# A change to a kernel

A Trainium2 kernel in raw Bass. Each change is traced through the code before it is run; then its result is given, and at the end why.

## The inputs

From the reference program:

~~~python
kernel_name = 'mk_decoder_postln_d2_seqx_r8_2ffb65'
~~~

The reference program's inputs, by name, type and shape:

~~~text
x: float32 [2, 256, 512]
ctx_4096: float32 [2, 512, 512]
mask_1x1xSxS2_ff0: float32 [1, 1, 256, 512]
L0_attn_wq: float32 [4096, 512]
L0_attn_wk: float32 [1024, 512]
L0_attn_wv: float32 [1024, 512]
L0_attn_wo: float32 [512, 4096]
L0_xattn_x1_scale: float32 [1]
L0_xattn_x1_zp: float32 [1]
L0_xattn_x2_scale: float32 [1]
L0_xattn_x2_zp: float32 [1]
L0_ffn_W_res: float32 [16, 512]
L0_ffn_W_pre: float32 [4, 512]
L0_ffn_W_post: float32 [4, 512]
L0_ffn_H_res_base: float32 [4, 4]
L0_ffn_H_pre_base: float32 [4]
L0_ffn_H_post_base: float32 [4]
L0_ffn_gate: float32 [1]
L0_ffn_W_branch: float32 [128, 128]
L1_attn_Wq: float32 [4096, 512]
L1_attn_Wk: float32 [1024, 512]
L1_attn_Wv: float32 [1024, 512]
L1_attn_Wo: float32 [512, 4096]
L1_attn_Wg: float32 [4096, 512]
L1_attn_Win: float32 [32, 512]
L1_attn_dt_bias: float32 [32]
L1_attn_A_log_bias: float32 [32]
L1_attn_gnorm_w: float32 [128]
L1_xattn_Wq: float32 [4096, 512]
L1_xattn_Wk: float32 [1024, 512]
L1_xattn_Wv: float32 [1024, 512]
L1_xattn_Wo: float32 [512, 4096]
L1_xattn_q_norm_w: float32 [128]
L1_xattn_k_norm_w: float32 [128]
L1_ffn_weight: float32 [512, 512]
L1_ffn_bias: float32 [512]
L1_ffn_lora_A: float32 [3, 16, 512]
L1_ffn_lora_B: float32 [3, 512, 16]
L1_ffn_lora_start_indices: int32 [4]
~~~

## The kernel

This version passes the check below. Parts that the changes do not touch are left out, as marked.

~~~python
from contextlib import ExitStack
import math
import concourse.bass as bass
from concourse import mybir
F32 = mybir.dt.float32
F32R = mybir.dt.float32r
BF16 = mybir.dt.bfloat16
I32 = mybir.dt.int32
ALU = mybir.AluOpType
ACT = mybir.ActivationFunctionType
AX = mybir.AxisListType
P = 128
B, L, D = 2, 256, 512
T = B * L
NT = T // P
KC = D // P
C = 512
CT = C // P
HD = 128
NG, GH = 8, 4
STEPS = GH * B
# ... lines 22 to 25 left out
SINK_BLOCK = 10
TAU = 0.1
STREAMS = 4
LORA, RANK = 3, 16
ROUND = 12582912.0
def decoder_kernel(nc, a, out):
    sems = {}
    with ExitStack() as ctx:
# ... lines 34 to 37 left out
        def over(name, shape, host, skip=0):
            return nc.alloc_sbuf_tensor_at(name, shape, F32R, offset=address[host] + skip)
        def sem(name):
            if name not in sems:
                sems[name] = ctx.enter_context(nc.semaphore(name))
            return sems[name]
        def due(value):
            return not isinstance(value, int) or value > 0
        x = sb("x", [P, NT, D])
        xT = sb("xT", [P, KC, T])
        wq = [sb(f"wq{i}", [P, KC, GH * HD]) for i in range(2)]
        wkv = [sb(f"wkv{i}", [P, KC, 2 * HD]) for i in range(2)]
        wo = [sb(f"wo{i}", [P, GH, D]) for i in range(2)]
        wg = [sb(f"wg{i}", [P, KC, GH * HD]) for i in range(2)]
# ... lines 52 to 54 left out
        attT = [sb(f"attT{i}", [P, GH, T]) for i in range(2)]
# ... lines 56 to 59 left out
        ident = sb("ident", [P, P])
# ... lines 61 to 70 left out
        half = sb("half", [P, NT])
        bank = [ctx.enter_context(nc.psum_tensor(f"bank{i}", [P, 512], F32)) for i in range(8)]
        q2 = sb("q2", [P, B * CT, D])
# ... lines 74 to 76 left out
        gate = sb("gate", [P, 4])
# ... lines 78 to 88 left out
        cols = sb("cols", [P, 10, NG * GH])
        gc = [sb(f"gc{i}", [P, 10, GH]) for i in range(2)]
        win = sb("win", [P, KC, NG * GH])
        hvec = sb("hvec", [NG * GH, 6])
        lower = sb("lower", [P, P])
        ones = sb("ones", [P, P])
        dvec = sb("dvec", [P, 4])
        yss = [sb(f"yss{i}", [P, 3, GH]) for i in range(2)]
        amask = sb("amask", [P, 2, C])
# ... lines 98 to 101 left out
        low = sb("low", [64, T])
# ... lines 103 to 105 left out
        sig = [sb(f"sig{i}", [P, GH * HD]) for i in range(2)]
        ysq = sb("ysq", [P, 2, GH * HD], BF16)
        def groups(engine, body, count=NG):
            for g in range(2):
                body(g, g)
            with engine.Fori(1, count // 2) as i:
                for p in range(2):
                    body(2 * i + p, p)
        def piped_groups(engine, body):
            for g in range(2):
                body(g, g, False)
            with engine.Fori(1, NG // 2 - 1) as i:
                for p in range(2):
                    body(2 * i + p, p, False)
            for g in range(NG - 2, NG):
                body(g, g % 2, g == NG - 1)
# ... lines 122 to 146 left out
        def product(eng, dst, lhs, rhs, start, stop):
            (a_high, a_low), (b_high, b_low) = lhs, rhs
            eng.matmul(dst, a_high, b_high, start=start, stop=False)
            eng.matmul(dst, a_low, b_high, start=False, stop=False)
            return eng.matmul(dst, a_high, b_low, start=False, stop=stop)
        def split(pool, high, low, t, ready):
            one = ones[:, 0:1].broadcast_to([P, t.shape[2]])
            for c in range(t.shape[1]):
                last = pool.tensor_tensor(high[:, c, :], t[:, c, :], one, ALU.mult)
            last.then_inc(sem("split"), 1)
            pool.wait_ge(sem("split"), ready - 1)
            for c in range(t.shape[1]):
                last = pool.tensor_tensor(low[:, c, :], t[:, c, :], high[:, c, :].bitcast(F32), ALU.subtract)
            last.then_inc(sem("split"), 1)
        def project_split(eng, dst, w, cols, rhs, done):
            for c in range(KC):
                last = product(eng, dst, (w[0][:, c, cols], w[1][:, c, cols]), (rhs[0][c][:, :], rhs[1][c][:, :]),
                               c == 0, c == KC - 1)
            last.then_inc(sem(done), 1)
        def out_split(eng, l, dst, t, heads, w):
            cols = slice(t * P, (t + 1) * P)
            for h in heads:
                last = product(eng, dst[:, :], (att_high[:, h, cols], att_low[:, h, cols]),
                               (w[0][:, h, :], w[1][:, h, :]), h == 0, h == GH - 1)
            if heads[-1] == GH - 1:
                last.then_inc(sem(f"{l}_out"), 1)
        def project(eng, dst, w, cols, rhs, done=None):
            for c in range(KC):
                last = eng.matmul(dst, w[:, c, cols], rhs[:, c, :], start=(c == 0), stop=(c == KC - 1))
            if done:
                last.then_inc(sem(done), 1)
        def out_mm(eng, l, p, dst, t, heads, cnt=None):
            for h in heads:
                last = eng.matmul(dst[:, :], attT[p][:, h, t * P:(t + 1) * P], wo[p][:, h, :],
                                  start=(h == 0), stop=(h == GH - 1))
            if heads[-1] == GH - 1:
                last.then_inc(sem(f"{l}_out"), 1)
# ... lines 184 to 189 left out
        def load_group(sp, l, g, p, extra=(), before=()):
            for name, per in before:
                sp.wait_ge(sem(name), per * (NG - 1 + g))
            for name, dst, src, used, per in (("wkv", wkv, a[f"{l}_wkv"], "kvdone", 1),
                                              ("wq", wq, a[f"{l}_wq"], "proj", 5), *extra,
                                              ("wo", wo, a[f"{l}_wo"], "out", 4)):
                if due(per * (g - 1)):
                    sp.wait_ge(sem(f"{l}_{used}"), per * (g - 1))
                sp.dma_start(dst[p][:, :, :], src[bass.ds(g, 1)].rearrange("a p c n -> (a p) c n"))\
                  .then_inc(sem(f"{l}_{name}{p}"), 16)
        att_high = over("att_high", [P, GH, T], "attT0")
        att_low = over("att_low", [P, GH, T], "attT1")
        wq_high = [over(f"wq_high{i}", [P, KC, GH * HD], f"wg{i}") for i in range(2)]
        wq_low = [over(f"wq_low{i}", [P, KC, GH * HD], f"wq{i}") for i in range(2)]
        wo_low = [over(f"wo_low{i}", [P, GH, D], f"wo{i}") for i in range(2)]
        l0_wo_high = over("l0_wo_high", [P, GH, D], "wg1")
        l0_wk = [over(f"l0_wk{i}", [P, KC, HD], f"kT{i}", T * 4) for i in range(2)]
        l0_xT = ([over(f"l0_xT_high{c}", [P, T], host, at) for c, (host, at) in
# ... lines 208 to 214 left out
        L0_SPLIT = 46
        def l0_tensor(pe):
# ... lines 217 to 219 left out
                pe.wait_ge(sem("split"), l0_wk_ready(n))
# ... lines 221 to 223 left out
            def value(n, p):
# ... lines 225 to 227 left out
                for t in range(NT):
                    for c in range(KC):
                        last = pe.matmul(bank[2][:, t * P:(t + 1) * P], xT[:, c, t * P:(t + 1) * P],
                                         wkv[p][:, c, HD:2 * HD], start=(c == 0), stop=(c == KC - 1))
# ... lines 232 to 238 stand in the diff
                    pe.wait_ge(sem("l0_unproj"), 5 * n + h)
                project_split(pe, bank[(h + 1) % 2][:, :], (wq_high[0], wq_low[p]),
                              slice(h * HD, (h + 1) * HD), l0_xT, "l0_proj")
            def body(g, p, last):
# ... lines 243 to 257 left out
                def turn_probs(s):
# ... lines 259 to 262 left out
                    src = prob[s % 2][:, 0, :]
                    for at in (0, P, 2 * P):
                        done = pe.transpose(dst[:, at:at + P], src[:, at:at + P], ident[:, :])
# ... lines 266 to 272 left out
                        pe.wait_ge(sem("att_low"), 8 * g + s - 1)
# ... lines 274 to 308 left out
                pe.wait_ge(sem("split"), l0_wo_ready(g, last))
                pe.wait_ge(sem("l0_scaled"), 8 * g + 8)
                pe.wait_ge(sem("att_low"), 8 * g + 6)
# ... lines 312 to 314 left out
                pe.wait_ge(sem("att_low"), 8 * g + 8)
                out_split(pe, "l0", bank[3], 0, [3], w)
                out_split(pe, "l0", bank[4], 1, [3], w)
# ... lines 318 to 324 stand in the diff
                query(0, 0, h)
            pe.wait_ge(sem("ld_const"), 6 * 16)
            piped_groups(nc.tensor, body)
        def l0_scalar(act):
            def value(n, p):
                act.wait_ge(sem("l0_kvdone"), n + 1)
# ... lines 331 to 334 left out
            def body(g, p, last):
                def exps(s):
# ... lines 337 to 339 left out
                    for n, (at, to) in enumerate(((0, P), (P, 3 * P))):
                        done = act.activation(prob[s % 2][:, 0, at:to], logit[s % 2][:, 0, at:to], ACT.Exp,
# ... lines 342 to 367 left out
                    act.wait_ge(sem("l0_out"), 4 * g)
# ... lines 369 to 383 left out
                pair(turned, 3)
# ... lines 385 to 394 stand in the diff
                rope_psum_copies(act, "l0", 0, h + 1, bank[(h + 1) % 2])
            piped_groups(nc.scalar, body)
        def l0_gpsimd(pool):
            def split_keys(n, p, ready):
                if due(8 * (n - p) + 16):
                    pool.wait_ge(sem(f"l0_wkv{p}"), 8 * (n - p) + 16)
                if due(5 * (n - 1) + 1):
                    pool.wait_ge(sem("l0_proj"), 5 * (n - 1) + 1)
                split(pool, l0_wk[0], l0_wk[1], wkv[p][:, :, 0:HD], ready)
            def body(g, p, last):
# ... lines 405 to 409 left out
                        pool.wait_ge(sem("l0_proj"), 5 * n)
# ... lines 411 to 414 left out
                    pool.wait_ge(sem("l0_out"), 4 * g)
# ... lines 416 to 431 left out
        def l0_vector(dve):
            def body(g, p, last):
# ... lines 434 to 452 left out
                def rest(s):
                    h, b = s // B, s % B
                    dve.wait_ge(sem("l0_headed"), 8 * g + s + 1)
                    at = (slice(None), h, slice(b * L, (b + 1) * L))
                    dve.tensor_tensor(att_low[at], bank[7 if s % 2 == 0 else 2][:, 0:L],
                                      att_high[at].bitcast(F32), ALU.subtract).then_inc(sem("att_low"), 1)
# ... lines 459 to 494 left out
                quantise(3)
# ... lines 496 to 508 stand in the diff
                rope_sum(dve, "l0", 0, h + 1, qT[0][:, h, :])
# ... lines 510 to 512 left out
            dve.tensor_scalar(gate[:, 1:2], gate[:, 0:1], -1.0, 80.0, ALU.mult, ALU.min).then_inc(sem("quant"), 1)
            piped_groups(nc.vector, body)
        TURN_BANKS = [5, 6, 7, 2]
        def ln_vector(dve, n, after=None):
# ... lines 517 to 531 left out
            pool.wait_ge(sem("half"), 1)
# ... lines 533 to 539 left out
                last.then_inc(sem("ln_turn"), 1)
        def ln_split(dve, n):
            for t in range(NT):
                dve.wait_ge(sem("ln_xT"), NT * n + t + 1)
# ... lines 544 to 550 stand in the diff
                dst = xT[:, :, t * P:(t + 1) * P] if high is None else high[:, :, t * P:(t + 1) * P]
                act.activation(dst,
                               bank[TURN_BANKS[t]][:, :].rearrange("p (c t) -> p c t", c=KC), ACT.Copy)\
                   .then_inc(sem("ln_xT"), 1)
        def fake_quant(eng, t, k, done, seen=0):
            s, z, r = quant[:, 2 * k:2 * k + 1], quant[:, 2 * k + 1:2 * k + 2], quant[:, 4 + k:5 + k]
            src, dst = t if isinstance(t, tuple) else (t, t)
# ... lines 558 to 564 left out
        def cross_vector(dve):
            q1 = attT[0]
            for t in range(NT):
                dve.wait_ge(sem("ln_xT"), t + 1)
                cols = slice(t * P, (t + 1) * P)
# ... lines 570 to 586 left out
                pe.wait_ge(sem("ln_xT"), NT * 1 + t + 1)
# ... lines 588 to 606 left out
        def step(dve, ins):
            tally[0] += 1
            ins.then_inc(sem("vector_step"), 1)
            dve.wait_ge(sem("vector_step"), tally[0])
# ... lines 611 to 712 left out
        def sink_rounds(eng, who, r0, n, h4=None, over_rows=None, over_cols=None):
# ... lines 714 to 766 left out
        def row(k):
            return qT[k // 4][0:NG * GH, k % 4, :]
# ... lines 769 to 771 left out
        def decay(b, blk):
# ... lines 773 to 792 stand in the diff
            act.activation(row(4), row(2), ACT.Ln).then_inc(sem("dt_scalar"), 1)
            act.wait_ge(sem("dt_vector"), 3)
            for b in range(B):
                last = act.activation(row(7)[:, b * L:b * L + P], row(6)[:, b * L:b * L + P], ACT.Exp, scale=-1.0,
# ... lines 797 to 809 stand in the diff
            dve.wait_ge(sem("dt_vector"), 2)
            step(dve, dve.scalar_tensor_tensor(row(3), row(2), -1.0, row(1), ALU.add, ALU.subtract))
            step(dve, dve.scalar_tensor_tensor(row(3), row(0), 0.0, row(3), ALU.max, ALU.subtract))
            dve.wait_ge(sem("dt_scalar"), 3)
# ... lines 814 to 820 left out
            dve.wait_ge(sem("dt_scalar"), 4)
            for b in range(B):
# ... lines 823 to 828 stand in the diff
                    sp.wait_ge(sem("l1_dexp"), 2 * (g - 1))
                src = a["g_rows"][bass.ds(GH * g, GH), b * L:(b + 1) * L]
                sp.dma_start(grow(b, p), src.unsqueeze(0).broadcast_to([P, GH, L])).then_inc(sem(f"l1_rows{b}{p}"), 16)
        def l1_tensor(pe):
            def body(g, p):
                turn = 8 * (g - p) + 16
# ... lines 835 to 841 stand in the diff
                    else:
# ... lines 843 to 850 stand in the diff
                        if due(6 * g + 3 * (b - 1) + n + 1):
# ... lines 852 to 855 left out
                def outputs(b):
                    pe.wait_ge(sem("l1_v"), g + 1)
                    for c in range(2):
                        n = 2 * b + c
                        pe.wait_ge(sem("l1_w"), 6 * g + 3 * b + (1 if c == 0 else 3))
                        if due(4 * g + n - 1):
                            pe.wait_ge(sem("l1_z"), 4 * g + n - 1)
                        for h in range(GH):
                            hs = slice(h * P, (h + 1) * P)
                            last = pe.matmul(bank[6 + c][:, hs], decay(b, c)[:, hs], v[p][:, 2 * b, :],
                                             start=True, stop=(c == 0))
                            if c:
                                last = pe.matmul(bank[6 + c][:, hs], decay(b, 2)[:, hs], v[p][:, 2 * b + 1, :],
                                                 start=False, stop=True)
# ... lines 870 to 900 stand in the diff
# ... lines 901 to 907 left out
# ... lines 908 to 927 stand in the diff
                        act.wait_ge(sem("l1_y"), 4 * (g - 1) + 2 * b + 2)
# ... lines 929 to 931 left out
                    act.activation(decay(b, 2), decay(b, 2), ACT.Exp).then_inc(sem("l1_dexp"), 1)
                def sigmoid(t):
                    s = sig[t % 2]
                    act.wait_ge(sem("l1_gclamp"), 4 * g + t + 1)
# ... lines 936 to 942 stand in the diff
                    act.activation(s[:, :], s[:, :], ACT.Exp, scale=-1.0).then_inc(sem("l1_sig"), 1)
                def squares(n):
                    act.wait_ge(sem("l1_y"), 4 * g + n + 1)
                    if due(4 * g + n - 1):
                        act.wait_ge(sem("l1_yrms"), 4 * g + n - 1)
                    for h in range(GH):
                        last = act.activation(ysq[:, n % 2, h * P:(h + 1) * P], bank[6 + n % 2][:, h * P:(h + 1) * P],
                                              ACT.Square, accum_out=yss[n % 2][:, 0, h:h + 1])
# ... lines 951 to 957 stand in the diff
                act.wait_ge(sem("l1_kvdone"), g + 1)
                if due(4 * (g - 1)):
                    act.wait_ge(sem("l1_y"), 4 * (g - 1))
                act.activation(v[p][:, 0:NT, :].rearrange("p a b -> p (a b)"), bank[2][:, :], ACT.Copy)\
                   .then_inc(sem("l1_v"), 1)
# ... lines 963 to 999 stand in the diff
                    dve.wait_ge(sem(f"l1_rows{b}{p}"), 8 * (g - p) + 16)
                    if due(4 * (g - 1) + 2 * b + 2):
                        dve.wait_ge(sem("l1_y"), 4 * (g - 1) + 2 * b + 2)
                    for c in range(2):
                        for h in range(GH):
                            last = dve.scalar_tensor_tensor(decay(b, 2 * c)[:, h * P:(h + 1) * P],
                                                            grow(b, p)[:, h, c * P:(c + 1) * P],
                                                            gc[p][:, 2 * b + c, h:h + 1], lower[:, :],
                                                            ALU.subtract, ALU.add)
# ... lines 1009 to 1017 stand in the diff
                    for n, col in enumerate((4 + 2 * b, 8 + b, 5 + 2 * b)):
# ... lines 1019 to 1025 left out
                def mean(n):
                    dve.wait_ge(sem("l1_ysq"), 4 * g + n + 1)
                    dve.tensor_scalar(yss[n % 2][:, 1, :], yss[n % 2][:, 0, :], 1.0 / HD, 1e-5,
                                      ALU.mult, ALU.add).then_inc(sem("l1_ymean"), 1)
# ... lines 1030 to 1041 stand in the diff
                dve.wait_ge(sem("l1_gc"), g + 1)
# ... lines 1043 to 1050 left out
                clamp(1)
# ... lines 1052 to 1066 stand in the diff
            dve.wait_ge(sem("rows_out"), 16)
            groups(nc.vector, body)
        KV_BANKS = [2, 7]
# ... lines 1070 to 1079 left out
                    sp.wait_ge(sem("kv_proj"), 4 * g + 4)
# ... lines 1081 to 1090 left out
        def kv_tensor(pe):
            def body(g, p):
                pe.wait_ge(sem(f"kv_w{p}"), 8 * (g - p) + 16)
                weights = kT[p][:, :].rearrange("p (c n) -> p c n", c=KC)
                for n in range(4):
                    if due(4 * g + n - 1):
                        pe.wait_ge(sem("kv_copied"), 4 * g + n - 1)
                    for i in range(2):
                        t = 2 * n + i
                        for c in range(KC):
                            last = pe.matmul(bank[KV_BANKS[n % 2]][:, i * 256:(i + 1) * 256],
                                             wg[t // CT][:, c, t % CT * P:(t % CT + 1) * P], weights[:, c, :],
                                             start=(c == 0), stop=(c == KC - 1))
                    last.then_inc(sem("kv_proj"), 1)
# ... lines 1105 to 1107 left out
        def kv_copy(act, unit):
            g, n = unit // 4, unit % 4
            p = g % 2
            act.wait_ge(sem("kv_proj"), unit + 1)
            if n == 0 and g >= 2:
                act.wait_ge(sem(f"kv_out{p}"), 32 * (g // 2))
            src = bank[KV_BANKS[n % 2]][:, :].rearrange("p (t c) -> p t c", t=2)
            for dst, at in ((logit, 0), (prob, HD)):
# ... lines 1116 to 1135 stand in the diff
                sp.dma_start(raw_keys(p, half_)[:, :],
                             source("kv_keys")[:, :, half_ * 512:(half_ + 1) * 512].rearrange("a p n -> (a p) n"))\
                  .then_inc(sem(f"x_keys{p}"), 16)
            if due(4 * (g - 1)):
                sp.wait_ge(sem("x_proj"), 4 * (g - 1))
            sp.dma_start(wq[p][:, :, :], source("x_wq").rearrange("a p c n -> (a p) c n"))\
              .then_inc(sem(f"x_wq{p}"), 16)
# ... lines 1143 to 1152 stand in the diff
            return X_SPLIT + (2 if isinstance(n, int) and n == 0 else 4 * n)
        def x_tensor(pe):
            def query(n, p, h):
                if h == 0:
                    pe.wait_ge(sem("split"), x_wq_ready(n))
# ... lines 1158 to 1181 left out
            def body(g, p, last_group):
                n, turn = g + 1, 8 * (g - p) + 16
# ... lines 1184 to 1213 left out
                        pe.wait_ge(sem("att_low"), X_LOW + 8 * g + s - 1)
# ... lines 1215 to 1243 left out
                pe.wait_ge(sem("split"), x_wo_ready(g, last_group))
                pe.wait_ge(sem("x_scaled"), 16 * g + 16)
                pe.wait_ge(sem("att_low"), X_LOW + 8 * g + 6)
# ... lines 1247 to 1249 left out
                pe.wait_ge(sem("att_low"), X_LOW + 8 * g + 8)
# ... lines 1251 to 1341 left out
            pool.wait_ge(sem("l1_gate"), 4 * (NG - 1))
# ... lines 1343 to 1375 left out
            pool.wait_ge(sem("l1_gate"), 4 * NG)
# ... lines 1377 to 1426 left out
                                      ALU.subtract).then_inc(sem("att_low"), 1)
# ... lines 1428 to 1462 left out
                pe.wait_ge(sem("ln_xT"), NT * 5)
# ... lines 1464 to 1469 left out
                pe.wait_ge(sem("low"), 2)
# ... lines 1471 to 1485 left out
                                  sel[:, b:b + 1], None, ALU.mult).then_inc(sem("low"), 1)
# ... lines 1487 to 1492 left out
        def _(sp):
            sp.dma_start(ones[:, :], a["ones"]).then_inc(sem("ld_xT"), 16)
            sp.dma_start(xT[:, :, :], a["xT"]).then_inc(sem("ld_xT"), 16)
# ... lines 1496 to 1512 left out
            sp.wait_ge(sem("l0_score"), 8 * NG)
            sp.wait_ge(sem("l0_out"), 4 * NG)
            for b in range(B):
# ... lines 1516 to 1545 stand in the diff
                sp.dma_start(dst, a[name]).then_inc(sem("ld_ffn"), 16)
# ... lines 1547 to 1552 left out
        def _(act):
            act.preload_act_table_set("natural_log_exp_and_others")
            l0_scalar(act)
# ... lines 1556 to 1561 stand in the diff
            ln_scalar(act, 3, xT_high)
# ... lines 1563 to 1565 left out
        def _(pool):
            pool.memset(half[:, :], -0.5).then_inc(sem("half"), 1)
            l0_gpsimd(pool)
            ln_gpsimd(pool, 0)
# ... lines 1570 to 1575 stand in the diff
            ln_gpsimd(pool, 3)
            pool.memset(low[:, :], 1.0).then_inc(sem("low_ones"), 1)
# ... lines 1578 to 1581 left out
        def _(pe):
# ... lines 1583 to 1588 left out
            pe.wait_ge(sem("kv_copied"), 4 * NG)
            ln_tensor(pe, 2)
# ... lines 1591 to 1597 stand in the diff
        @block.vector
# ... lines 1599 to 1615 left out
def kernel(**inputs):
# ... lines 1617 to 1635 left out
    first = np.where(rows[:P, None] >= 107, key[None, :P], f32(1.0))
# ... lines 1637 to 1684 left out
    aps["g_rows"] = nc.dram_tensor("g_rows", (NG * GH, T), mb.dt.float32, kind="Internal").ap()
# ... lines 1686 to 1691 left out
~~~

## The check

Each version is built for the chip and then run in the instruction-level simulator with its race detector on. The run must end, and the outputs must be finite and agree with the reference within bounds. A version can fail by a data race, a semaphore race, a deadlock, NaN or inf, wrong values, a read of memory that it has not written, or a refusal by the build. The simulator fills memory that was never written with NaN and refuses most reads of bytes that still belong to an earlier tile. The race detector takes semaphore waits and drains, with what follows from them, as order. Queue order serves between TensorE's matmuls and transposes, except in the row-tile case below; on another engine it does not order a compute instruction's write after an earlier compute instruction's read, whatever the distance. It also counts as data races, when nothing orders them, two engines on one PSUM bank and 32-partition quadrant, reads included; two matmuls from different row tiles of one tiling mode into one bank and quadrant; and two Pool instructions in which different Q7 cores both read or both write the same 16 partitions, the cores being counted from each operand's start partition. A wait on an engine's compute instruction covers its earlier compute instructions. Most reads of SBUF or PSUM bytes last written under another tensor's name are refused, padding included.

## Change 1, to the kernel above

~~~diff
--- before.py
+++ after.py
@@ -232,7 +232,7 @@
                 last.then_inc(sem("l0_kvdone"), 1)
             def query(n, p, h):
                 if isinstance(n, int) and n == 0:
-                    pe.wait_ge(sem("xT_low"), 2 * KC)
+                    pe.wait_ge(sem("low_part"), 2 * KC)
                 else:
                     pe.wait_ge(sem("split"), 6 * n)
                 if due(5 * n + h):
@@ -318,7 +318,7 @@
                 pe.wait_ge(sem("l0_unproj"), 5 * (g + 2) if not last else 5 * NG)
                 out_split(pe, "l0", bank[1], 2, [0, 1, 2, 3], w)
                 out_split(pe, "l0", bank[0], 3, [0, 1, 2, 3], w)
-            pe.wait_ge(sem("xT_low"), KC)
+            pe.wait_ge(sem("low_part"), KC)
             key(0, 0)
             value(0, 0)
             for h in range(GH):
@@ -385,10 +385,10 @@
                 pair(headed, 3)
             act.wait_ge(sem("ld_xT"), 2 * 16)
             for c in range(KC):
-                act.activation(l0_xT[0][c][:, :], xT[:, c, :], ACT.Copy).then_inc(sem("first_high"), 1)
+                act.activation(l0_xT[0][c][:, :], xT[:, c, :], ACT.Copy).then_inc(sem("high_part"), 1)
             act.wait_ge(sem("l0_wq0"), 16)
             for c in range(KC):
-                act.activation(wq_high[0][:, c, :], wq[0][:, c, :], ACT.Copy).then_inc(sem("first_high"), 1)
+                act.activation(wq_high[0][:, c, :], wq[0][:, c, :], ACT.Copy).then_inc(sem("high_part"), 1)
             rope_psum_copies(act, "l0", 0, 0, bank[0])
             value(0, 0)
             for h in range(GH):
@@ -496,13 +496,13 @@
                 for t in range(NT):
                     residual_add(dve, "l0", g, t, bank[OUT_BANKS[t]])
             for c in range(KC):
-                dve.wait_ge(sem("first_high"), c + 1)
+                dve.wait_ge(sem("high_part"), c + 1)
                 dve.tensor_tensor(l0_xT[1][c][:, :], xT[:, c, :], l0_xT[0][c][:, :].bitcast(F32), ALU.subtract)\
-                   .then_inc(sem("xT_low"), 1)
+                   .then_inc(sem("low_part"), 1)
             for c in range(KC):
-                dve.wait_ge(sem("first_high"), KC + c + 1)
+                dve.wait_ge(sem("high_part"), KC + c + 1)
                 dve.tensor_tensor(wq_low[0][:, c, :], wq[0][:, c, :], wq_high[0][:, c, :].bitcast(F32),
-                                  ALU.subtract).then_inc(sem("xT_low"), 1)
+                                  ALU.subtract).then_inc(sem("low_part"), 1)
             dve.wait_ge(sem("ld_const"), 6 * 16)
             rope_sum(dve, "l0", 0, 0, kT[0][:, 0:T])
             for h in range(GH):
@@ -544,7 +544,7 @@
                 cols = slice(t * P, (t + 1) * P)
                 dve.tensor_tensor(xT_low[:, :, cols],
                                   bank[TURN_BANKS[t]][:, :].rearrange("p (c t) -> p c t", c=KC),
-                                  xT_high[:, :, cols].bitcast(F32), ALU.subtract).then_inc(sem("xT_low"), 1)
+                                  xT_high[:, :, cols].bitcast(F32), ALU.subtract).then_inc(sem("low_part"), 1)
         def ln_scalar(act, n, high=None):
             for t in range(NT):
                 act.wait_ge(sem("ln_turn"), NT * n + t + 1)
@@ -773,20 +773,53 @@
             flat = probT[b][:, :, :].rearrange("p a b -> p (a b)")
             return flat[:, blk * 512:(blk + 1) * 512] if blk < 2 else tmp[6 + b][:, :]
         L1_OUT = [1, 0, 3, 4]
+        xT_high = over("xT_high", [P, KC, T], "q2")
+        l1_xT = ([xT_high[:, c, :] for c in range(KC)],
+                 [over(f"l1_xT_low{c}", [P, T], host, T * 4)[:, :] for c, host in enumerate(("kT0", "kT1", "v0", "v1"))])
+        l1_wk = [over(f"l1_wk{i}", [P, KC, HD], "amask", i * C * 4) for i in range(2)]
+        l1_wq_high = over("l1_wq_high", [P, KC, GH * HD], "wq1")
+        l1_wg = [over(f"l1_wg_{part}", [P, KC, GH * HD], host) for part, host in (("high", "wg1"), ("low", "wg0"))]
+        l1_wo_high = over("l1_wo_high", [P, GH, D], "wo1")
+        L1_HIGH, L1_LOW, L1_ATT = 2 * KC, 2 * KC, STEPS * NG
+        def high_weights(act, high, t):
+            for c in range(KC):
+                last = act.activation(high[:, c, :], t[:, c, :], ACT.Copy)
+            last.then_inc(sem("high_part"), 1)
+        def low_weights(eng, done, high, low, t):
+            for c in range(KC):
+                last = eng.tensor_tensor(low[:, c, :], t[:, c, :], high[:, c, :].bitcast(F32), ALU.subtract)
+            last.then_inc(sem(done), 1)
+        def l1_wo_high_at(g):
+            return L1_HIGH + 2 + KC + 3 * g + 1
+        def l1_high_first(act):
+            act.wait_ge(sem("l1_wq0"), 16)
+            high_weights(act, l1_wq_high, wq[0])
+            act.wait_ge(sem("l1_wg0"), 16)
+            high_weights(act, l1_wg[0], wg[0])
+        def l1_split_keys(pool, n, p):
+            if due(8 * (n - p) + 16):
+                pool.wait_ge(sem(f"l1_wkv{p}"), 8 * (n - p) + 16)
+            if due(5 * (n - 1) + 1):
+                pool.wait_ge(sem("l1_proj"), 5 * (n - 1) + 1)
+            split(pool, l1_wk[0], l1_wk[1], wkv[p][:, :, 0:HD], L0_SPLIT + 4 * n + 2)
         def dt_tensor(pe):
             pe.wait_ge(sem("ld_l1"), 16 * 4)
             pe.wait_ge(sem("ln_xT"), NT * 3)
             for c in range(KC):
-                last = pe.matmul(bank[0][0:NG * GH, :], win[:, c, :], xT[:, c, :], start=(c == 0), stop=(c == KC - 1))
+                last = pe.matmul(bank[7][0:NG * GH, :], win[:, c, :], xT[:, c, :], start=(c == 0), stop=(c == KC - 1))
             last.then_inc(sem("dt"), 1)
+        def dt_turn(pe):
             pe.wait_ge(sem("dt_vector"), 4)
             for n in range(10):
                 src, at = ((row(6), n * P), (row(5), (n - 4) * P), (row(7), (n - 8) * L))[(n >= 4) + (n >= 8)]
-                last = pe.transpose(bank[1][:, n * 32:(n + 1) * 32], src[:, at:at + P], ident[0:32, 0:32])
+                last = pe.transpose(bank[5][:, n * 32:(n + 1) * 32], src[:, at:at + P], ident[0:32, 0:32])
             last.then_inc(sem("dt_turn"), 1)
         def dt_scalar(act):
             act.wait_ge(sem("ld_l1"), 16 * 4)
             act.activation(hvec[:, 2:3], hvec[:, 1:2], ACT.Exp).then_inc(sem("dt_scalar"), 1)
+            act.wait_ge(sem("ln_xT"), NT * 3)
+            for c in range(KC):
+                act.activation(xT_high[:, c, :], xT[:, c, :], ACT.Copy).then_inc(sem("high_part"), 1)
             act.wait_ge(sem("dt_vector"), 1)
             act.activation(row(1), row(1), ACT.Exp).then_inc(sem("dt_scalar"), 1)
             act.wait_ge(sem("dt_vector"), 2)
@@ -797,13 +830,17 @@
                                       bias=row(6)[:, b * L + P - 1:b * L + P])
             last.then_inc(sem("dt_scalar"), 1)
             act.wait_ge(sem("dt_turn"), 1)
-            act.activation(cols[:, :, :].rearrange("p a b -> p (a b)"), bank[1][:, 0:320], ACT.Copy)\
+            act.activation(cols[:, :, :].rearrange("p a b -> p (a b)"), bank[5][:, 0:320], ACT.Copy)\
                .then_inc(sem("dt_scalar"), 1)
         def dt_vector(dve):
             dve.wait_ge(sem("dt_scalar"), 1)
             step(dve, dve.tensor_scalar(hvec[:, 3:4], hvec[:, 2:3], -1.0, None, ALU.mult))
+            for c in range(KC):
+                dve.wait_ge(sem("high_part"), L1_HIGH + 2 + c + 1)
+                dve.tensor_tensor(l1_xT[1][c], xT[:, c, :], l1_xT[0][c].bitcast(F32), ALU.subtract)\
+                   .then_inc(sem("low_part"), 1)
             dve.wait_ge(sem("dt"), 1)
-            step(dve, dve.tensor_scalar(row(0), bank[0][0:NG * GH, :], hvec[:, 0:1], None, ALU.add))
+            step(dve, dve.tensor_scalar(row(0), bank[7][0:NG * GH, :], hvec[:, 0:1], None, ALU.add))
             dve.scalar_tensor_tensor(row(1), row(0), -1.0, row(0), ALU.mult, ALU.min).then_inc(sem("dt_vector"), 1)
             dve.wait_ge(sem("dt_scalar"), 2)
             dve.tensor_scalar(row(2), row(1), 1.0, None, ALU.add).then_inc(sem("dt_vector"), 1)
@@ -823,6 +860,30 @@
                 last = dve.tensor_tensor(row(7)[:, b * L:b * L + P], row(7)[:, b * L:b * L + P],
                                          row(5)[:, b * L:b * L + P], ALU.mult)
             last.then_inc(sem("dt_vector"), 1)
+        def weights_of(name, g):
+            return a[name][bass.ds(g, 1)].rearrange("a p c n -> (a p) c n")
+        def l1_load_keys(sp, g, p):
+            if due(g - 1):
+                sp.wait_ge(sem("l1_kvdone"), g - 1)
+            sp.dma_start(wkv[p][:, :, :], weights_of("l1_wkv", g)).then_inc(sem(f"l1_wkv{p}"), 16)
+        def l1_load_queries(sp, g):
+            if due(5 * g):
+                sp.wait_ge(sem("l1_proj"), 5 * g)
+            sp.dma_start(wq[0][:, :, :], weights_of("l1_wq", g)).then_inc(sem("l1_wq0"), 16)
+        def l1_load_gates(sp, g):
+            if due(4 * g):
+                sp.wait_ge(sem("l1_gate"), 4 * g)
+            sp.dma_start(wg[0][:, :, :], weights_of("l1_wg", g)).then_inc(sem("l1_wg0"), 16)
+        def l1_load_outputs(sp, g):
+            if due(4 * g):
+                sp.wait_ge(sem("l1_out"), 4 * g)
+            sp.dma_start(wo[0][:, :, :], weights_of("l1_wo", g)).then_inc(sem("l1_wo0"), 16)
+        def l1_load_ahead(sp, g, p):
+            l1_load_keys(sp, g, p)
+            l1_load_rows(sp, g, p)
+            l1_load_queries(sp, g)
+            l1_load_gates(sp, g)
+            l1_load_outputs(sp, g)
         def l1_load_rows(sp, g, p):
             for b in range(B):
                 if due(2 * (g - 1)):
@@ -835,7 +896,8 @@
                 def q(h, waits):
                     if due(waits):
                         pe.wait_ge(sem("l1_unproj"), waits)
-                    project(pe, bank[(h + 1) % 2][:, :], wq[p], slice(h * HD, (h + 1) * HD), xT, "l1_proj")
+                    project_split(pe, bank[(h + 1) % 2][:, :], (l1_wq_high, wq_low[0]),
+                                  slice(h * HD, (h + 1) * HD), l1_xT, "l1_proj")
                 def gates(t):
                     if t < 2:
                         pe.wait_ge(sem("l1_unproj"), 5 * g + 4 + t)
@@ -843,8 +905,9 @@
                         if due(4 * g + t - 1):
                             pe.wait_ge(sem("l1_gclamp"), 4 * g + t - 1)
                     for c in range(KC):
-                        last = pe.matmul(bank[(t + 1) % 2][:, :], xT[:, c, t * P:(t + 1) * P], wg[p][:, c, :],
-                                         start=(c == 0), stop=(c == KC - 1))
+                        last = product(pe, bank[(t + 1) % 2][:, :],
+                                       [part[c][:, t * P:(t + 1) * P] for part in l1_xT],
+                                       [part[:, c, :] for part in l1_wg], c == 0, c == KC - 1)
                     last.then_inc(sem("l1_gate"), 1)
                 def scores(b):
                     for n, (kt, qt) in enumerate(((0, 0), (0, 1), (1, 1))):
@@ -870,31 +933,33 @@
                         last.then_inc(sem("l1_y"), 1)
                 def turn_z(n):
                     pe.wait_ge(sem("l1_z"), 4 * g + n + 1)
-                    pe.wait_ge(sem("l1_headed"), 4 * g + n)
+                    pe.wait_ge(sem("att_low"), L1_ATT + 4 * g + n)
                     for h in range(GH):
                         last = pe.transpose(bank[2][:, h * P:(h + 1) * P],
-                                            q2[:, 4 * p + n, h * P:(h + 1) * P], ident[:, :])
+                                            q2[:, KC + n, h * P:(h + 1) * P], ident[:, :])
                     last.then_inc(sem("l1_zturn"), 1)
                 def out_tile(t):
-                    pe.wait_ge(sem("l1_headed"), 4 * g + t + 1)
-                    out_mm(pe, "l1", p, bank[L1_OUT[t]], t, [0, 1, 2, 3])
-                pe.wait_ge(sem(f"l1_wkv{p}"), turn)
+                    pe.wait_ge(sem("att_low"), L1_ATT + 4 * g + t + 1)
+                    out_split(pe, "l1", bank[L1_OUT[t]], t, [0, 1, 2, 3], (l1_wo_high, wo_low[0]))
+                pe.wait_ge(sem("split"), L0_SPLIT + 4 * g + 2)
                 if due(4 * (g - 1) + 2):
                     pe.wait_ge(sem("l1_added"), 4 * (g - 1) + 2)
-                project(pe, bank[0][:, :], wkv[p], slice(0, HD), xT, "l1_proj")
-                if due(4 * g):
-                    pe.wait_ge(sem("l1_headed"), 4 * g)
+                project_split(pe, bank[0][:, :], l1_wk, slice(0, HD), l1_xT, "l1_proj")
+                pe.wait_ge(sem(f"l1_wkv{p}"), turn)
+                pe.wait_ge(sem("att_low"), L1_ATT + 4 * g)
                 for t in range(NT):
                     for c in range(KC):
                         last = pe.matmul(bank[2][:, t * P:(t + 1) * P], xT[:, c, t * P:(t + 1) * P],
                                          wkv[p][:, c, HD:2 * HD], start=(c == 0), stop=(c == KC - 1))
                 last.then_inc(sem("l1_kvdone"), 1)
-                pe.wait_ge(sem(f"l1_wq{p}"), turn)
+                pe.wait_ge(sem("split"), L0_SPLIT + 4 * g + 3)
                 q(0, 0)
+                if isinstance(g, int) and g == 0:
+                    dt_turn(pe)
                 q(1, 5 * g + 1)
                 q(2, 5 * g + 2)
                 q(3, 5 * g + 3)
-                pe.wait_ge(sem(f"l1_wg{p}"), turn)
+                pe.wait_ge(sem("split"), L0_SPLIT + 4 * g + 4)
                 gates(0)
                 gates(1)
                 pe.wait_ge(sem("l1_rope"), 5 * g + 5)
@@ -908,20 +973,20 @@
                 pe.wait_ge(sem("l1_v"), g + 1)
                 turn_z(0)
                 turn_z(1)
-                pe.wait_ge(sem(f"l1_wo{p}"), turn)
+                outputs(1)
+                pe.wait_ge(sem("low_part"), L1_LOW + KC + g + 1)
                 pe.wait_ge(sem("l1_gclamp"), 4 * g + 4)
                 out_tile(0)
-                outputs(1)
                 out_tile(1)
                 turn_z(2)
                 turn_z(3)
                 pe.wait_ge(sem("l1_w"), 6 * g + 6)
                 out_tile(2)
                 out_tile(3)
-            pe.wait_ge(sem("dt_scalar"), 5)
+            pe.wait_ge(sem("low_part"), L1_LOW + KC)
             groups(nc.tensor, body)
         def l1_scalar(act):
-            def body(g, p):
+            def body(g, p, last_group):
                 def decays(b):
                     act.wait_ge(sem(f"l1_rows{b}{p}"), 8 * (g - p) + 16)
                     if due(4 * (g - 1) + 2 * b + 2):
@@ -936,7 +1001,7 @@
                     if due(4 * g + t - 1):
                         act.wait_ge(sem("l1_sil"), 4 * g + t - 1)
                     at = 3 * (4 * g + t)
-                    act.activation(s[:, :], q2[:, 4 * p + t, :], ACT.Exp, scale=-1.0).then_inc(sem("l1_sig"), 1)
+                    act.activation(s[:, :], q2[:, KC + t, :], ACT.Exp, scale=-1.0).then_inc(sem("l1_sig"), 1)
                     act.wait_ge(sem("l1_sig"), at + 1)
                     act.activation(s[:, :], s[:, :], ACT.Ln, bias=ones[:, 0:1]).then_inc(sem("l1_sig"), 1)
                     act.wait_ge(sem("l1_sig"), at + 2)
@@ -951,7 +1016,9 @@
                     last.then_inc(sem("l1_ysq"), 1)
                 def headed(n):
                     act.wait_ge(sem("l1_zturn"), 4 * g + n + 1)
-                    act.activation(attT[p][:, :, n * P:(n + 1) * P],
+                    if due(4 * g):
+                        act.wait_ge(sem("l1_out"), 4 * g)
+                    act.activation(att_high[:, :, n * P:(n + 1) * P],
                                    bank[2][:, :].rearrange("p (h t) -> p h t", h=GH), ACT.Copy,
                                    scale=dvec[:, 0:1]).then_inc(sem("l1_headed"), 1)
                 rope_psum_copies(act, "l1", g, 0, bank[0])
@@ -963,37 +1030,62 @@
                 for j in range(4):
                     rope_psum_copies(act, "l1", g, j + 1, bank[(j + 1) % 2])
                 decays(0)
+                act.wait_ge(sem("l1_wo0"), 16 * (g + 1))
+                high_weights(act, l1_wo_high, wo[0])
                 sigmoid(0)
                 sigmoid(1)
                 decays(1)
+                if not last_group:
+                    act.wait_ge(sem("l1_wq0"), 16 * (g + 2))
+                    high_weights(act, l1_wq_high, wq[0])
                 sigmoid(2)
                 sigmoid(3)
                 squares(0)
                 squares(1)
-                if due(4 * (g - 1)):
-                    act.wait_ge(sem("l1_out"), 4 * (g - 1))
                 headed(0)
                 headed(1)
+                if not last_group:
+                    act.wait_ge(sem("l1_wg0"), 16 * (g + 2))
+                    high_weights(act, l1_wg[0], wg[0])
                 squares(2)
                 squares(3)
                 headed(2)
                 headed(3)
-            groups(nc.scalar, body)
+            piped_groups(nc.scalar, body)
+        def l1_gpsimd_first(pool):
+            l1_split_keys(pool, 0, 0)
+            pool.wait_ge(sem("high_part"), L1_HIGH + 1)
+            low_weights(pool, "split", l1_wq_high, wq_low[0], wq[0])
         def l1_gpsimd(pool):
-            def body(g, p):
+            def body(g, p, last_group):
+                n = g + 1
+                def gated(t):
+                    pool.wait_ge(sem("l1_sig"), 3 * (4 * g + t + 1))
+                    pool.tensor_tensor(q2[:, KC + t, :], q2[:, KC + t, :], sig[t % 2][:, :],
+                                       ALU.mult).then_inc(sem("l1_sil"), 1)
                 for j in range(5):
                     rope_sin_part(pool, "l1", g, j)
+                if not last_group:
+                    l1_split_keys(pool, n, 1 - p)
+                gated(0)
+                gated(1)
+                if not last_group:
+                    pool.wait_ge(sem("high_part"), l1_wo_high_at(g) + 1)
+                    low_weights(pool, "split", l1_wq_high, wq_low[0], wq[0])
+                gated(2)
+                gated(3)
                 for t in range(NT):
-                    pool.wait_ge(sem("l1_sig"), 3 * (4 * g + t + 1))
-                    pool.tensor_tensor(q2[:, 4 * p + t, :], q2[:, 4 * p + t, :], sig[t % 2][:, :],
-                                       ALU.mult).then_inc(sem("l1_sil"), 1)
-                for n in range(NT):
-                    pool.wait_ge(sem("l1_ymean"), 4 * g + n + 1)
-                    if due(4 * g + n - 1):
-                        pool.wait_ge(sem("l1_z"), 4 * g + n - 1)
-                    pool.tensor_tensor(yss[n % 2][:, 2, :], yss[n % 2][:, 1, :], half[:, :], ALU.pow)\
+                    pool.wait_ge(sem("l1_ymean"), 4 * g + t + 1)
+                    if due(4 * g + t - 1):
+                        pool.wait_ge(sem("l1_z"), 4 * g + t - 1)
+                    pool.tensor_tensor(yss[t % 2][:, 2, :], yss[t % 2][:, 1, :], half[:, :], ALU.pow)\
                         .then_inc(sem("l1_yrms"), 1)
-            groups(nc.gpsimd, body)
+                if not last_group:
+                    pool.wait_ge(sem("high_part"), l1_wo_high_at(g) + 2)
+                    low_weights(pool, "split", l1_wg[0], l1_wg[1], wg[0])
+            pool.wait_ge(sem("high_part"), L1_HIGH + 2)
+            low_weights(pool, "split", l1_wg[0], l1_wg[1], wg[0])
+            piped_groups(nc.gpsimd, body)
         def l1_vector(dve):
             def body(g, p):
                 def exponents(b):
@@ -1009,9 +1101,9 @@
                     last.then_inc(sem("l1_dsub"), 1)
                 def clamp(t):
                     dve.wait_ge(sem("l1_gate"), 4 * g + t + 1)
-                    if due(4 * (g - 1) + t - 3):
-                        dve.wait_ge(sem("l1_zturn"), 4 * (g - 1) + t - 3)
-                    dve.tensor_scalar(q2[:, 4 * p + t, :], bank[(t + 1) % 2][:, :], -44.0, None, ALU.max)\
+                    if due(4 * (g - 1) + t + 1):
+                        dve.wait_ge(sem("l1_zturn"), 4 * (g - 1) + t + 1)
+                    dve.tensor_scalar(q2[:, KC + t, :], bank[(t + 1) % 2][:, :], -44.0, None, ALU.max)\
                        .then_inc(sem("l1_gclamp"), 1)
                 def weights(b):
                     dve.wait_ge(sem("l1_dexp"), 2 * g + b + 1)
@@ -1030,12 +1122,18 @@
                 def gated(n):
                     dve.wait_ge(sem("l1_yrms"), 4 * g + n + 1)
                     dve.wait_ge(sem("l1_sil"), 4 * g + n + 1)
-                    z = q2[:, 4 * p + n, :]
+                    z = q2[:, KC + n, :]
                     for h in range(GH):
                         hs = slice(h * P, (h + 1) * P)
                         last = dve.scalar_tensor_tensor(z[:, hs], bank[6 + n % 2][:, hs],
                                                         yss[n % 2][:, 2, h:h + 1], z[:, hs], ALU.mult, ALU.mult)
                     last.then_inc(sem("l1_z"), 1)
+                def rest(n):
+                    dve.wait_ge(sem("l1_headed"), 4 * g + n + 1)
+                    at = (slice(None), slice(None), slice(n * P, (n + 1) * P))
+                    dve.scalar_tensor_tensor(att_low[at], bank[2][:, :].rearrange("p (h t) -> p h t", h=GH),
+                                             dvec[:, 0:1], att_high[at].bitcast(F32), ALU.mult, ALU.subtract)\
+                       .then_inc(sem("att_low"), 1)
                 if due(6 * (g - 1)):
                     dve.wait_ge(sem("l1_w"), 6 * (g - 1))
                 dve.tensor_copy(gc[p][:, :, :], cols[:, :, bass.ds(GH * g, GH)]).then_inc(sem("l1_gc"), 1)
@@ -1052,15 +1150,21 @@
                 weights(0)
                 clamp(2)
                 clamp(3)
+                dve.wait_ge(sem("high_part"), l1_wo_high_at(g))
+                low_weights(dve, "low_part", l1_wo_high, wo_low[0], wo[0])
                 mean(0)
                 mean(1)
                 gated(0)
                 gated(1)
                 weights(1)
+                rest(0)
+                rest(1)
                 mean(2)
                 mean(3)
                 gated(2)
                 gated(3)
+                rest(2)
+                rest(3)
                 for t in range(NT):
                     residual_add(dve, "l1", g, t, bank[L1_OUT[t]])
             dve.wait_ge(sem("dt_scalar"), 5)
@@ -1116,20 +1220,16 @@
                 last = act.activation(flat(dst[p])[:, n * 256:(n + 1) * 256].rearrange("p (t c) -> p t c", t=2),
                                       src[:, :, at:at + HD], ACT.Copy)
             last.then_inc(sem("kv_copied"), 1)
-        xT_high = over("xT_high", [P, KC, T], "q2")
         xT_low = over("xT_low", [P, KC, T], "xT")
         x_xT = [[t[:, c, :] for c in range(KC)] for t in (xT_high, xT_low)]
-        X_SPLIT = L0_SPLIT
-        X_LOW = 8 * NG
+        X_SPLIT = L0_SPLIT + 4 * NG
+        X_LOW = (STEPS + NT) * NG
         wo_high = over("wo_high", [P, GH, D], "q2", KC * T * 4)
         def raw_keys(p, half_):
             return tmp[4 * p + half_]
-        def x_load(sp, g, p, first=False):
+        def x_load_inputs(sp, g, p):
             def source(name):
                 return a[name][bass.ds(g, 1)]
-            if first:
-                sp.wait_ge(sem("l1_rope"), 5 * NG)
-                sp.wait_ge(sem("l1_out"), 4 * (NG - 1 + g))
             if due(2 * (g - 1)):
                 sp.wait_ge(sem("x_kturn"), 2 * (g - 1))
             for half_ in range(2):
@@ -1143,10 +1243,10 @@
             if due(8 * (g - 1)):
                 sp.wait_ge(sem("x_value"), 8 * (g - 1))
             sp.dma_start(flat(v[p]), source("kv_values").rearrange("a p n -> (a p) n")).then_inc(sem(f"x_values{p}"), 16)
+        def x_load_outputs(sp, g, p):
             if due(4 * (g - 1)):
                 sp.wait_ge(sem("x_out"), 4 * (g - 1))
-            sp.dma_start(wo[p][:, :, :], source("x_wo").rearrange("a p c n -> (a p) c n"))\
-              .then_inc(sem(f"x_wo{p}"), 16)
+            sp.dma_start(wo[p][:, :, :], weights_of("x_wo", g)).then_inc(sem(f"x_wo{p}"), 16)
         def x_wo_ready(g, last_group=False):
             return X_SPLIT + 4 * g + (4 if last_group else 6)
         def x_wq_ready(n):
@@ -1516,30 +1616,37 @@
                 sp.dma_start(wg[b][:, :, :], a["ctxT"][b]).then_inc(sem(f"ld_ctxT{b}"), 16)
             for g in range(2):
                 kv_weights_load(sp, g, g)
-            for g in range(2):
-                load_group(sp, "l1", g, g, (), (("l0_kvdone", 1), ("l0_proj", 5), ("l0_out", 4)))
+            for name, per in (("l0_kvdone", 1), ("l0_proj", 5)):
+                sp.wait_ge(sem(name), per * NG)
+            l1_load_keys(sp, 0, 0)
+            l1_load_queries(sp, 0)
+            l1_load_outputs(sp, 0)
             kv_sync(sp)
-            gate_load = (("wg", wg, a["l1_wg"], "gate", 4),)
-            for g in range(2):
-                sp.wait_ge(sem("kv_proj"), 4 * NG)
-                sp.dma_start(wg[g][:, :, :], a["l1_wg"][g]).then_inc(sem(f"l1_wg{g}"), 16)
-            for g in range(2):
-                sp.wait_ge(sem(f"kv_out{g}"), 32 * NG // 2)
+            sp.wait_ge(sem("kv_proj"), 4 * NG)
+            l1_load_gates(sp, 0)
+            for p in range(2):
+                sp.wait_ge(sem(f"kv_out{p}"), 32 * NG // 2)
             sp.wait_ge(sem("dt_vector"), 3)
             sp.dma_start(a["g_rows"], row(6)).then_inc(sem("rows_out"), 16)
             sp.wait_ge(sem("rows_out"), 16)
-            for g in range(2):
-                l1_load_rows(sp, g, g)
+            l1_load_rows(sp, 0, 0)
+            l1_load_ahead(sp, 1, 1)
             with nc.sync.Fori(1, NG // 2) as i:
                 for p in range(2):
-                    load_group(sp, "l1", 2 * i + p, p, gate_load)
-                    l1_load_rows(sp, 2 * i + p, p)
+                    l1_load_ahead(sp, 2 * i + p, p)
+            sp.wait_ge(sem("l1_rope"), 5 * NG)
+            sp.wait_ge(sem("l1_gate"), 4 * NG)
+            sp.wait_ge(sem("l1_y"), 4 * NG)
             for g in range(2):
-                x_load(sp, g, g, True)
+                x_load_inputs(sp, g, g)
+            sp.wait_ge(sem("l1_out"), 4 * NG)
+            for g in range(2):
+                x_load_outputs(sp, g, g)
             sp.dma_start(amask[:, :, :], a["amask"]).then_inc(sem("ld_mask"), 16)
             with nc.sync.Fori(1, NG // 2) as i:
                 for p in range(2):
-                    x_load(sp, 2 * i + p, p)
+                    x_load_inputs(sp, 2 * i + p, p)
+                    x_load_outputs(sp, 2 * i + p, p)
             sp.wait_ge(sem("x_proj"), 4 * (NG - 1))
             sp.dma_start(wq[0][:, :, :], a["ffn_w"]).then_inc(sem("ld_ffn"), 16)
             for dst, name in ((loraA[:, :, :], "loraA"), (loraB[:, :], "loraB"), (lim[:, :], "lim")):
@@ -1556,6 +1663,7 @@
             ln_scalar(act, 0)
             mix_scalar(act)
             sink_scalar(act)
+            l1_high_first(act)
             ln_scalar(act, 2)
             dt_scalar(act)
             l1_scalar(act)
@@ -1570,6 +1678,7 @@
             ln_gpsimd(pool, 1)
             mix_gpsimd(pool)
             sink_gpsimd(pool)
+            l1_gpsimd_first(pool)
             ln_gpsimd(pool, 2)
             l1_gpsimd(pool)
             x_gpsimd_first(pool)
@@ -1591,7 +1700,7 @@
             dt_tensor(pe)
             l1_tensor(pe)
             ln_tensor(pe, 3)
-            pe.wait_ge(sem("xT_low"), 2 * KC + NT)
+            pe.wait_ge(sem("low_part"), L1_LOW + KC + NG + NT)
             x_tensor(pe)
             ln_tensor(pe, 4)
             ffn_tensor(pe)
~~~

### Trace

1. The hunks in order.
- L0: `xT_low` becomes `low_part`, `first_high` becomes `high_part`.
- New overlays: l1_xT_low on the upper halves of kT/v, l1_wk on amask, l1_wq_high on wq1, l1_wg on wg1/wg0, l1_wo_high on wo1; `xT_high` on q2 is only moved up.
- dt: the product moves to bank 7, the turns to bank 5 inside group 0, and ACT/DVE write the xT parts.
- SP: new loaders into the single buffers wq0, wg0, wo0.
- l1 tensor: split products, `outputs(1)` moved earlier, waits on att_low.
- l1 scalar, pool, vector: high/low weight passes, q2 slots `KC + t`, `rest(n)`.
- x: X_SPLIT and X_LOW offsets, `x_load` cut in two. The main blocks gain `l1_high_first` and `l1_gpsimd_first`.

2. Count of `high_part`, incremented by ACT alone. L0 gives 4+4=8=L1_HIGH. `l1_high_first` gives 9 and 10, dt_scalar 11 to 14. Group g adds wo, wq, wg: 15+3g, 16+3g, 17+3g. `l1_wo_high_at(g)` = 8+2+4+3g+1 = 15+3g. Pool waits +1 for wq and +2 for wg. DVE in dt waits 11..14. The last group adds only wo, value 36, which DVE awaits at g=7 (15+21). These agree.

3. Count of `low_part`, DVE alone. L0 gives 8, dt makes 12, each group one more. PE waits 12+g+1 before out_tile, then 12+8+4=24 after ln 3. `ln_split` supplies the last four. All rename sites in L0 match.

4. Count of `split`, Pool alone. It is 46 after L0. Keys 0 give 47, 48; wq gives 49; wg gives 50. Group g then adds four for n=g+1: 46+4n+1 through +4. PE waits 46+4g+2, +3, +4. Group 7 adds none, so the total is 78 = X_SPLIT. att_low is 64 after L0 plus four per group, 96, and X_LOW=(8+4)*8=96.

5. Does the single wq0 buffer race? `wq_low[0]` lies on wq0. Pool computes it in place after the ACT wait, and PE waits on split. The load of group g+1 waits `l1_proj` 5(g+1), so PE is done with low and high, and PE had waited for Pool. ACT writes wq1 only after `l1_wq0` 16(g+2). wg0 hangs on l1_gate 4(g+1) likewise, and wo0 on l1_out. Closed for group 0 (nothing due), group 3 (20 before its load) and group 7 (35).

6. First writers of the overlays. wq0 and wkv0 are loaded after l0_kvdone 8 and l0_proj 40, and wo0 also after l0_out 32. ACT writes l1_wg high on wg1 after `l1_wg0`, whose DMA follows kv_proj 32, so the ctxT reads are finished. The xT low parts overwrite the kT upper halves. PE passes kv_copied 32 before ln 2, ACT's `ln_xT` 12 follows that, and DVE waits on ACT. l1_wk fills amask exactly (2×2048 bytes); the later amask DMA follows l1_rope 40, hence the last key product.

7. Can the start deadlock? ACT in `l1_high_first` awaits l1_wg0, so SP must pass `kv_sync` and kv_proj 32. PE requires kv_copied 32 before ln_tensor 2, whose turns ACT's ln_scalar(2) needs. ACT's kv copies therefore must lie before ln_scalar(2), and `l1_high_first` sits directly before it, after sink_scalar. SP needs nothing from ln 2 until `dt_vector` 3, which comes after the gate load. Pool awaits 9, which ACT supplies without Pool. No cycle.

8. The dt path. PE passes low_part 12, computes keys, values and q(0), and then `dt_turn` awaits dt_vector 4. DVE gives the low parts before dt and needs only ACT's copies. ACT waits dt_turn, and q(1) waits l1_unproj from ACT later. That runs. Could scores touch bank 5 while ACT copies cols? PE waits `l1_rope` 5 first, and DVE ropes only after dt_scalar 5, the cols copy. The score lines are left out, but they use what rope produces. Bank 7 is read by DVE before dt_vector 1, long before outputs.

9. l1_wk reuse on Pool: a WAR on its own queue is not order. `l1_split_keys(n)` waits l1_proj 5(n-1)+1, and PE reached that only after split 46+4(n-1)+2, covering Pool's earlier read. For n=1 it is 1, for n=4 16, for n=7 31. The key semaphore value 8*(n-p)+16 gives 16 at n=1 p=1 and 32 at n=2 p=0.

10. q2 is now single-buffered at 4+t; xT_high fills slots 0..3 (8192 bytes), so they are disjoint. clamp waits l1_zturn 4(g-1)+t+1: at g=1, t=0 that is 1, the turn of the same slot. DVE, Pool and ACT accesses of that slot all precede l1_z, which the turn awaited.

11. Bank 2 has two readers, ACT `headed(n)` and DVE `rest(n)`. rest waits l1_headed 4g+n+1. turn_z(n+1) waits att_low 64+4g+n+1, so the next ACT read cannot overlap rest(n). The next value product waits 64+4g. The v copy is covered by `l1_v`. att_high is rewritten only after l1_out 4g, and att_low follows it.

12. In-group order. PE: turn_z(0), turn_z(1), outputs(1), out tiles. turn_z(1) needs rest(0), which follows weights(1). That needs scores(1) and decays(1). scores(1) is not among the printed lines after the turns, so it belongs to the omitted ones before them. outputs(1) needs l1_z 4g+1 and 4g+2, given by gated(0), gated(1) earlier. ACT's wg pass needs l1_gate 4(g+1), gates already issued. Pool's yrms for 2 and 3 follow squares(2), which need l1_y from outputs(1). SP's outputs load of group g+1 waits l1_out 4(g+1); ACT asks for it only in group g+1. No cycle.

13. The hand-over to x. Pool keeps `wait l1_gate, 4*(NG-1)` before work that writes wq_high[0] on wg0. Formerly group 7 did not use wg0; now it does. Is the unchanged 28 a race? Splitting wq[0] needs x_wq0 data, and that DMA now follows SP's `l1_gate` 4*NG. Pool's wait on that load is in omitted lines, but the split reads the loaded wq and its producer wait orders it. x_wo follows l1_out 32, which covers wo0, wo1 and the upper q2. v and tmp loads follow l1_y 32 and l1_rope 40.

14. Legality: Pool touches only SBUF; `rest` has one PSUM tensor input; writes to PSUM stay with TensorE; high and low are read under the names that wrote them.

15. Forecast: counts, reuse waits and phase borders all hold. The riskiest new access is x's write of wq_high[0] over wg0 against group 7's gates, closed by `sp.wait_ge(sem("l1_gate"), 4 * NG)` ahead of the x_wq load. A pass is expected.

Verdict before the run: it passes the check (chance of passing: 82 in 100).

### Result

The version passed the check.

## Why change 1 passed

A near version failed with a data race:

~~~text
RaceCondition: Single-core race (core 0)
READ(xT) without proper synchronization with prior op WRITE(xT) which is Activation instruction #492, but this READ is only synchronized with Activation instructions through #487.
Prior Instruction I-1284 : ACT Activation wait:S[ln_turn]>=9 out=[dt.float32@xT_set:[[2048, 128], [512, 4], [1, 128]]] in=[dt.float32@bank5_set:[[512, 128], [1, 512]], 0, 1, 0] func=ActivationFunctionType.Copy  update:S[ln_xT]++1
Current Instruction I-1293 : ACT Activation out=[dt.float32r@xT_high_68_set:[[2048, 128], [1, 512]]] in=[dt.float32@xT_set:[[2048, 128], [1, 512]], 0, 1, 0] func=ActivationFunctionType.Copy  update:S[high_part]++1
~~~

From that version to this one:

~~~diff
--- before.py
+++ after.py
@@ -818,4 +818,5 @@
             act.wait_ge(sem("ld_l1"), 16 * 4)
             act.activation(hvec[:, 2:3], hvec[:, 1:2], ACT.Exp).then_inc(sem("dt_scalar"), 1)
+            act.wait_ge(sem("ln_xT"), NT * 3)
             for c in range(KC):
                 act.activation(xT_high[:, c, :], xT[:, c, :], ACT.Copy).then_inc(sem("high_part"), 1)
@@ -1227,10 +1228,7 @@
         def raw_keys(p, half_):
             return tmp[4 * p + half_]
-        def x_load(sp, g, p, first=False):
+        def x_load_inputs(sp, g, p):
             def source(name):
                 return a[name][bass.ds(g, 1)]
-            if first:
-                sp.wait_ge(sem("l1_rope"), 5 * NG)
-                sp.wait_ge(sem("l1_out"), 4 * (NG - 1 + g))
             if due(2 * (g - 1)):
                 sp.wait_ge(sem("x_kturn"), 2 * (g - 1))
@@ -1246,8 +1244,8 @@
                 sp.wait_ge(sem("x_value"), 8 * (g - 1))
             sp.dma_start(flat(v[p]), source("kv_values").rearrange("a p n -> (a p) n")).then_inc(sem(f"x_values{p}"), 16)
+        def x_load_outputs(sp, g, p):
             if due(4 * (g - 1)):
                 sp.wait_ge(sem("x_out"), 4 * (g - 1))
-            sp.dma_start(wo[p][:, :, :], source("x_wo").rearrange("a p c n -> (a p) c n"))\
-              .then_inc(sem(f"x_wo{p}"), 16)
+            sp.dma_start(wo[p][:, :, :], weights_of("x_wo", g)).then_inc(sem(f"x_wo{p}"), 16)
         def x_wo_ready(g, last_group=False):
             return X_SPLIT + 4 * g + (4 if last_group else 6)
@@ -1637,10 +1635,17 @@
                 for p in range(2):
                     l1_load_ahead(sp, 2 * i + p, p)
+            sp.wait_ge(sem("l1_rope"), 5 * NG)
+            sp.wait_ge(sem("l1_gate"), 4 * NG)
+            sp.wait_ge(sem("l1_y"), 4 * NG)
             for g in range(2):
-                x_load(sp, g, g, True)
+                x_load_inputs(sp, g, g)
+            sp.wait_ge(sem("l1_out"), 4 * NG)
+            for g in range(2):
+                x_load_outputs(sp, g, g)
             sp.dma_start(amask[:, :, :], a["amask"]).then_inc(sem("ld_mask"), 16)
             with nc.sync.Fori(1, NG // 2) as i:
                 for p in range(2):
-                    x_load(sp, 2 * i + p, p)
+                    x_load_inputs(sp, 2 * i + p, p)
+                    x_load_outputs(sp, 2 * i + p, p)
             sp.wait_ge(sem("x_proj"), 4 * (NG - 1))
             sp.dma_start(wq[0][:, :, :], a["ffn_w"]).then_inc(sem("ld_ffn"), 16)
~~~

The change makes ACT read what ACT itself wrote. `ln_scalar` evacuates the turned banks into `xT`, each copy raising `ln_xT`; `dt_scalar` then copies `xT[:, c, :]` into `xT_high`. Each such copy reads 512 columns, so it takes in all four tiles, the last one included. Queue order on ACT does not cover a read after a write here. `act.wait_ge(sem("ln_xT"), NT * 3)` does: twelve increments mean that all four copies of the third turn have completed.

The near version lacks that line. Its message names the pair: I-1284, an ACT copy from bank5 into `xT` that raises `ln_xT`, and I-1293, the ACT copy of the whole 512 columns into `xT_high` that raises `high_part`. ACT was synchronised only through #487, while the write is #492. The near version also kept the old `x_load` waits and lacked SP's waits on `l1_gate` and `l1_y`; its message does not speak of those, and no run shows them alone.

The deciding rule, that a same-engine read after write needs a wait or an explicit drain, TensorE's matmuls and transposes apart, comes from the check's description and the message. The Trainium skill's VectorE page measures the same hazard on trn2, with a ScalarE accumulator output used as the next `scale` among the cases.

The trace in hindsight. The forecast was right, but no step tested the place where the near version broke. Step 8 traces the dt path and leaves out ACT's read of `xT` after ACT's own write, closed by the added wait on `ln_xT` 12. Step 13 did close the other difference, SP's `l1_gate` and `l1_y` waits.

Step 6 is true in "ACT's `ln_xT` 12 follows that, and DVE waits on ACT", but it uses the wait only for the kT reuse, not for the read of `xT`. Step 5 is false in "group 3 (20 before its load)": `l1_load_queries` waits `l1_proj` 5 * g, which is 15 before the load of group 3, and 20 stands before that of group 4. Its conclusion is unaffected. The recounted totals hold: `high_part` 36, `split` 78, `att_low` 96, `low_part` 24.

Steps 7, 8, 12 and 13 rested partly on left-out lines; the pass settles their doubts for the simulator.

To carry over. When a change makes an engine read a tensor that the same engine wrote just before, look for a wait from which the completion of its last write follows, or for an explicit drain.
